# A change to a kernel

A Trainium2 kernel in raw Bass. Each change is traced through the code before it is run; then its result is given, and at the end why.

## The inputs

From the reference program:

~~~python
kernel_name = 'mk_gnn_preln_d1_gnn_r8_573406'
_drawn_inputs = setup_inputs
def setup_inputs(seed: int=0):
    np.random.seed(seed)
    _w = jnp.asarray
    def _rec_inputs():
        import jax
        import jax.numpy as jnp
        _gk = jax.random.key(seed)
        x = -0.000202 + 1 * jax.random.normal(jax.random.fold_in(_gk, 1), (6250, 128), jnp.float32)
        src = jax.random.randint(jax.random.fold_in(_gk, 2), (200000,), 0, 6250, jnp.int32)
        dst = jnp.minimum((6250 * jax.random.uniform(jax.random.fold_in(_gk, 3), (200000,)) ** 2.0).astype(jnp.int32), 49999)
        _o = jnp.argsort(dst, stable=True)
        src = src[_o]
        dst = dst[_o]
        edge_attr_128 = -5.16925e-05 + 1.00005 * jax.random.normal(jax.random.fold_in(_gk, 12), (200000, 128), jnp.float32)
        return (x, src, dst, edge_attr_128)
    x, src, dst, edge_attr_128 = _rec_inputs()
    def _L0_gnn_setup():
        import jax, jax.numpy as jnp
        import numpy as np
        C = 128
        N_NODES = 6250
        N_EDGES = 100000
        BN_EPS = 1e-05
        def batchnorm(h, w, b):
            mu = jnp.mean(h, axis=0)
            var = jnp.mean((h - mu) ** 2, axis=0)
            return (h - mu) * jax.lax.rsqrt(var + BN_EPS) * w + b
        key = jax.random.key(seed)
        ks = jax.random.split(key, 10)
        lim1 = 1.0 / np.sqrt(2 * C)
        lim2 = 1.0 / np.sqrt(2 * C)
        return {'x': jax.random.normal(ks[0], (N_NODES, C), dtype=jnp.float32), 'edge_index': jax.random.randint(ks[1], (2, N_EDGES), 0, N_NODES), 'edge_attr': jax.random.normal(ks[2], (N_EDGES, C), dtype=jnp.float32), 'u': jax.random.normal(ks[3], (256, C), dtype=jnp.float32), 'batch': jax.random.randint(ks[4], (N_NODES,), 0, 256), 'w1': jax.random.uniform(ks[5], (C, 2 * C), jnp.float32, -lim1, lim1), 'b1': jax.random.uniform(ks[6], (C,), jnp.float32, -lim1, lim1), 'bn1_w': jnp.ones((C,), jnp.float32), 'bn1_b': jnp.zeros((C,), jnp.float32), 'w2': jax.random.uniform(ks[7], (C, 2 * C), jnp.float32, -lim2, lim2), 'b2': jax.random.uniform(ks[8], (C,), jnp.float32, -lim2, lim2), 'bn2_w': jnp.ones((C,), jnp.float32), 'bn2_b': jnp.zeros((C,), jnp.float32)}
    _L0_gnn_all = _L0_gnn_setup()
    _L0_gnn_in = {k: v for k, v in _L0_gnn_all.items() if k in ('u', 'w1', 'b1', 'bn1_w', 'bn1_b', 'w2', 'b2', 'bn2_w', 'bn2_b')}
    del _L0_gnn_all
    return {'x': x, 'src': src, 'dst': dst, 'edge_attr_128': edge_attr_128, 'L0_gnn_u': _L0_gnn_in['u'], 'L0_gnn_w1': _L0_gnn_in['w1'], 'L0_gnn_b1': _L0_gnn_in['b1'], 'L0_gnn_bn1_w': _L0_gnn_in['bn1_w'], 'L0_gnn_bn1_b': _L0_gnn_in['bn1_b'], 'L0_gnn_w2': _L0_gnn_in['w2'], 'L0_gnn_b2': _L0_gnn_in['b2'], 'L0_gnn_bn2_w': _L0_gnn_in['bn2_w'], 'L0_gnn_bn2_b': _L0_gnn_in['bn2_b']}
def setup_inputs(seed=0):
    import zlib
    import numpy as np
    out = dict(_drawn_inputs(seed))
    spreads = {'L0_gnn_bn1_w': (1.0, 0.586),
     'L0_gnn_bn1_b': (0.0, 0.8),
     'L0_gnn_bn2_w': (1.0, 0.2),
     'L0_gnn_bn2_b': (0.0, 0.1)}
    factors = {'L0_gnn_b1': 8.0, 'L0_gnn_b2': 8.0}
    for name, (base, spread) in spreads.items():
        noise = np.random.default_rng([zlib.crc32(name.encode()), seed]).standard_normal(out[name].shape)
        drawn = base * np.exp(spread * noise) if base else spread * noise
        out[name] = jnp.asarray(drawn.astype(out[name].dtype))
    for name, factor in factors.items():
        out[name] = (out[name] * factor).astype(out[name].dtype)
    return out
~~~

## The kernel

This version passes the check below. Parts that the changes do not touch are left out, as marked.

~~~python
from contextlib import ExitStack
import concourse.bass as bass
from concourse import mybir
F32 = mybir.dt.float32
BF16 = mybir.dt.bfloat16
I32 = mybir.dt.int32
U32 = mybir.dt.uint32
ALU = mybir.AluOpType
ACT = mybir.ActivationFunctionType
AX_X = mybir.AxisListType.X
ds = bass.ds
P = 128
K = 4
GE = P * K
U = 12
H = 3
CU = U // H
EB = 6
NPS = 3
PU = U // 2
WIN = 48
HALF = 64
BANK = 512
LN_EPS = 1e-5
BN_EPS = 1e-5
LT = 7
ACT_TILES = 3
GAP = 20
RING = 10
EDGE_BANKS = 2
def wait(eng, sem, value):
    if isinstance(value, int) and value <= 0:
        return
    eng.wait_ge(sem, value)
def norm(it, s, unroll):
    return it + s // unroll, s % unroll
def exists(it):
    return not (isinstance(it, int) and it < 0)
def gnn_kernel(nc, x, src, dst, edge_attr, w1, b1, bn1_w, bn1_b, w2, b2, bn2_w, bn2_b, out):
    N, C = x.shape
    E = edge_attr.shape[0]
    assert C == P
    NT = -(-N // P)
    NP = NT * P
    N_LAST = N - (NT - 1) * P
    LTURNS = NT // LT
    assert LTURNS * LT == NT
    FULL = E // GE
    TURNS = FULL // U
    SHORT = FULL - TURNS * U
    assert TURNS >= 3 and SHORT == EB and FULL % H == 0
    LOOPED = TURNS * U
    TAIL_ROWS = (E - FULL * GE) // K
    assert 0 < TAIL_ROWS < P and FULL * GE + TAIL_ROWS * K == E
    GROUPS = FULL + 1
    BLK = -(-GROUPS // P)
    B_ROWS = FULL - (BLK - 1) * P
    TAIL_E = TAIL_ROWS * K
    PICKED = range(GAP + 2, LOOPED, GAP)
    REGULAR = GROUPS - len(PICKED)
    assert FULL not in PICKED and PICKED[-1] < LOOPED
    X_TILES = 2
    X_TURNS = (NT - 1) // X_TILES
    assert X_TURNS * X_TILES == NT - 1 and 1 + X_TURNS < TURNS
    def picked_to(n):
        return sum(1 for g in PICKED if g < n)
    def regular_to(n):
        return n - picked_to(n)
    def blocks_of(step):
        return [(j * NT + a, j, a) for j, g in enumerate(PICKED) for a in range(NT)
                if g - (GAP - 1) + a * (GAP - 1) // NT == step]
    def rows_of(n):
        return P if n < FULL else TAIL_ROWS
    CHUNKS = FULL // H
    SWIN = BANK
    NWIN = -(-N // SWIN)
    TABLE = max(NWIN * SWIN, N + WIN)
    PARTS = TURNS - 1
    COLS = -(-N // PARTS)
    assert PARTS <= P and PARTS * COLS <= TABLE and 2 * COLS <= GROUPS * K
    CH = BANK
    CHF = N // CH
# ... lines 83 to 85 left out
    CH_TAIL = N - CHF * CH
    assert CH_TAIL <= P
    p_dram = nc.dram_tensor("p_table", [NP, C], F32, kind="Internal").ap()
    z_dram = nc.dram_tensor("z_edges", [CHUNKS + 1, P, H * GE], F32, kind="Internal").ap()
    cnt_dram = nc.dram_tensor("counts", [PARTS * COLS], F32, kind="Internal").ap()
    inv_dram = nc.dram_tensor("inverse_counts", [PARTS * COLS], F32, kind="Internal").ap()
    base_dram = nc.dram_tensor("base_row_dram", [BLK * P], I32, kind="Internal").ap()
    with ExitStack() as ctx:
        def sb(name, shape, dt=F32):
            return ctx.enter_context(nc.sbuf_tensor(name, shape, dt))
        def sem(name):
            return ctx.enter_context(nc.semaphore(name))
        ps = ctx.enter_context(nc.psum_tensor("ps", [P, 8, BANK], F32))
# ... lines 99 to 103 left out
        iota = sb("iota", [P, SWIN])
        w1_sb = sb("w1_sb", [P, 2 * C])
        w2_sb = sb("w2_sb", [P, 2 * C])
        wT = sb("wT", [P, 4, C])
        vecs = sb("vecs", [P, 6])
        x_sb = sb("x_sb", [P, NT, C])
        hT = sb("hT", [P, NP])
        agg = sb("agg", [P, 2, TABLE])
        agg_flat = agg[:, :, :].rearrange("p a n -> p (a n)")
        node_hot = agg[:, 0, 0:RING * GE].rearrange("p (r e) -> p r e", e=GE)
        src_all = agg[:, 0, RING * GE:(RING + 2) * GE].bitcast(I32).rearrange("p (r e) -> p r e", e=GE)
        assert (RING + 2) * GE <= TABLE
        node_id = sb("node_id", [P, NT])
        src_idx = sb("src_idx", [P, GROUPS, K], I32)
        rel_dst = sb("rel_dst", [P, GROUPS, K])
        abs_dst = sb("abs_dst", [P, GROUPS, K])
        base_row = sb("base_row", [1, BLK * P], I32)
        flag = sb("flag", [1, 1], I32)
        IB = BLK * GE
        assert 5 * IB <= 2 * TABLE
        raw = [agg_flat[:, i * IB:(i + 1) * IB] for i in range(5)]
# ... lines 125 to 149 left out
        cnt_part, inv_part = [src_space[0:PARTS, i * COLS:(i + 1) * COLS] for i in range(2)]
        bn_mv = sb("bn_mv", [P, 2])
        bn_k = sb("bn_k", [P, 5])
        stats2 = sb("stats2", [P, CHF + 1, 6])
        bn2_mv = sb("bn2_mv", [P, 2])
        bn2_k = sb("bn2_k", [P, 5])
        ratio_buf = edge_buf[:, 0:U3, :]
        res_buf = edge_buf[:, U3:2 * U3, :]
        node_buf = g_buf[:, 0:U3, :]
        x_st = [e_buf[:, b:b + 2, :].rearrange("p a b -> p (a b)")[:, 0:LT * P] for b in (0, 2)]
        ln_st = g_buf[:, 0, 0:NT * 6].rearrange("p (t f) -> p t f", f=6)
        ln_mv = g_buf[:, 1, 0:NT * 2].rearrange("p (t f) -> p t f", f=2)
        rstd, ln_bias = [g_buf[:, 2, i * NT:(i + 1) * NT] for i in range(2)]
        x_cleared = sem("x_cleared")
        x_first = sem("x_first")
        x_second = sem("x_second")
        x_in = sem("x_in")
        w_in = sem("w_in")
        vec_in = sem("vec_in")
# ... lines 169 to 195 left out
        p_out = sem("p_out")
        e_in = [sem(f"e_in{h}") for h in range(2)]
        z_out = [sem(f"z_out{h}") for h in range(2)]
        g_in = [sem(f"g_in{s}") for s in range(U)]
        e_turned = sem("e_turned")
        eT_ready = sem("eT_ready")
        q_ready = sem("q_ready")
        q_saved = sem("q_saved")
        g_turned = sem("g_turned")
        picked_saved = sem("picked_saved")
        src_row_in = [sem(f"src_row_in{b}") for b in range(2)]
        src_ready = sem("src_ready")
        node_hot_ready = sem("node_hot_ready")
        node_hot_used = sem("node_hot_used")
        sums_cleared = sem("sums_cleared")
        x_again = sem("x_again")
        z_counted = sem("z_counted")
        z_saved = sem("z_saved")
        bn_step = sem("bn_step")
        late_step = sem("late_step")
# ... lines 216 to 263 left out
        def count(it, s):
            return it * U + s
        tr_bank = [ps[:, b:b + 2, :].rearrange("p a b -> p (a b)")[:, 0:LT * P] for b in (0, 4)]
        p_bank = [ps[:, b:b + 2, :].rearrange("p a b -> p (a b)")[:, 0:LT * P] for b in (2, 6)]
        edge_bank = [ps[:, b, :] for b in range(EDGE_BANKS)]
        z_bank = ps[:, 2, :]
        pick_bank = ps[:, 3, :]
        g_bank = [ps[:, 4 + b, :] for b in range(2)]
        cnt_bank = ps[:, 6, 0:WIN]
        src_bank = ps[:, 7, :]
        win_bank = [ps[:, 6 + b, :] for b in range(2)]
        iota_row = ps[:, 5, 0:WIN]
        y_bank = [ps[:, b, :] for b in range(U3)]
        turn_bank = [ps[:, U3 + b, :] for b in range(U3)]
        def edge_turns(eng, turn):
            turn(0, U)
            with eng.Fori(1, TURNS) as it:
                turn(it, U)
            turn(TURNS, SHORT)
        def scale_tiles(eng, it, tiles, scale):
            eng.wait_ge(ln_ready, it + 1)
            wait(eng, x_turned, it - 1)
            for t in tiles:
                tile = it * LT + t
                scale(x_st[it % 2][:, t * P:(t + 1) * P], x_sb[:, tile, :], rstd[:, tile:tile + 1], ln_bias[:, tile:tile + 1])
        def load_indices(eng, raw_idx, ids, landed):
            b0 = (BLK - 1) * P * GE
            eng.dma_start(raw_idx[:, 0:BLK - 1, :], ids[0:b0].rearrange("(j g e) -> g j e", g=P, e=GE)).then_inc(landed, 16)
            eng.dma_start(raw_idx[0:B_ROWS, BLK - 1, :], ids[b0:FULL * GE].rearrange("(g e) -> g e", e=GE)).then_inc(landed, 16)
            eng.dma_start(raw_idx[B_ROWS:B_ROWS + 1, BLK - 1, 0:TAIL_E],
                          ids[FULL * GE:E].rearrange("(g e) -> g e", g=1)).then_inc(landed, 16)
            eng.dma_start(raw_idx[B_ROWS:B_ROWS + 1, BLK - 1, TAIL_E:GE],
                          ids[FULL * GE:FULL * GE + GE - TAIL_E].rearrange("(g e) -> g e", g=1)).then_inc(landed, 16)
        def node_chunks(eng, step):
            for s in range(U3):
                step(0, s, CH)
            with eng.Fori(1, TURNS3) as it:
                for s in range(U3):
                    step(it, s, CH)
            step(TURNS3, 0, CH_TAIL)
        block = ctx.enter_context(nc.Block())
        @block.sync
        def _(sp):
            def load_x(t0, t1, landed):
                sp.dma_start(x_sb[:, t0:t1, :], x[t0 * P:t1 * P, :].rearrange("(t p) c -> p t c", p=P)).then_inc(landed, 16)
            last_x = NT - 1
            load_x(0, LT, x_first)
            load_x(LT, 3 * LT, x_second)
            load_x(3 * LT, last_x, x_in)
            sp.wait_ge(x_cleared, 1)
            sp.dma_start(x_sb[0:N_LAST, last_x, :], x[last_x * P:N, :]).then_inc(x_in, 16)
            sp.wait_ge(idx_cleared, 2)
            load_indices(sp, src_raw, src, src_in)
# ... lines 317 to 320 left out
            for it in range(LTURNS):
                sp.wait_ge(p_kept, it + 1)
                sp.dma_start(p_view[:, it, :, :], x_sb[:, it * LT:(it + 1) * LT, :]).then_inc(p_out, 16)
            sp.wait_ge(x_turned, LTURNS)
            def load_edges(c):
                half = c % 2
                wait(sp, e_turned, c * H - EB + H)
                sp.dma_start(e_buf[:, half * H:(half + 1) * H, :], e_full[:, c * H:(c + 1) * H, :]).then_inc(e_in[half], 16)
            def z_complete(n):
                wait(sp, z_saved, regular_to(n))
                wait(sp, picked_saved, picked_to(n))
            def store_z(c):
                half = c % 2
                z_complete(c * H + H)
                sp.dma_start(z_dram[c, :, :], z_buf[:, half * H:(half + 1) * H, :].rearrange("p a b -> p (a b)")).then_inc(z_out[half], 16)
            def load_bases():
                sp.wait_ge(base_ready, 1)
                sp.dma_start(base_dram.rearrange("(j g) -> g j", g=P), base_i[:, :], allow_slow_non_contiguous=True).then_inc(base_out, 16)
                sp.wait_ge(base_out, 16)
                sp.dma_start(base_row[:, :], base_dram.rearrange("(o g) -> o g", o=1)).then_inc(base_in, 16)
            def load_sources(j):
                n = PICKED[j]
                wait(sp, src_ready, j - 1)
                sp.dma_start(src_all[:, j % 2, :], src[n * GE:(n + 1) * GE].partition_broadcast(P)).then_inc(src_row_in[j % 2], 16)
            for c in range(CHUNKS):
                load_edges(c)
                if c == 1:
                    load_bases()
                    sp.wait_ge(idx_kept, 3 * BLK)
                    load_sources(0)
                    load_sources(1)
                for j in range(2, len(PICKED)):
                    if (PICKED[j] - GAP) // H - 4 == c:
                        load_sources(j)
                if c >= 2:
                    store_z(c - 2)
            sp.wait_ge(e_turned, FULL - H)
            sp.dma_start(e_buf[0:TAIL_ROWS, 0, :], e_tail).then_inc(e_in[0], 16)
            store_z(CHUNKS - 2)
            def store_rest():
                store_z(CHUNKS - 1)
                z_complete(GROUPS)
                sp.dma_start(z_dram[CHUNKS, :, 0:TAIL_E], z_buf[:, 0, 0:TAIL_E]).then_inc(z_out[0], 16)
            def all_z_stored():
                sp.wait_ge(z_out[0], 16 * (CHUNKS // 2 + 1))
                sp.wait_ge(z_out[1], 16 * (CHUNKS // 2))
            def load_z(it, c):
                if isinstance(it, int) and it == 0 and c == 0:
                    sp.wait_ge(e_turned, GROUPS)
                    for landed in z_out:
                        sp.wait_ge(landed, 16 * U)
                if isinstance(it, int) and it == 0 and c == 2:
                    store_rest()
                    all_z_stored()
                    sp.wait_ge(z_counted, GROUPS)
                wait(sp, lin_ready, (it - 1) * PU + -(-(c * H + H) // 2))
                sp.dma_start(zi_buf[:, c * H:(c + 1) * H, :].rearrange("p a b -> p (a b)"),
                             z_dram[ds(it * CU + c, 1), :, :].rearrange("n p f -> (n p) f")).then_inc(z_in[c], 16)
            def invert_counts():
                sp.dma_start(cnt_dram.rearrange("(o n) -> o n", o=1), agg[0:1, 1, 0:PARTS * COLS]).then_inc(cnt_out, 16)
                sp.wait_ge(cnt_out, 16)
                sp.dma_start(cnt_part, cnt_dram.rearrange("(p n) -> p n", p=PARTS)).then_inc(cnt_in, 16)
                sp.wait_ge(cnt_step, 3)
                sp.dma_start(inv_dram.rearrange("(p n) -> p n", p=PARTS), inv_part).then_inc(inv_out, 16)
            def take_inverse(n):
                sp.dma_start(agg[:, 1, ds(n * COLS, COLS)], inv_dram[ds(n * COLS, COLS)].partition_broadcast(P)).then_inc(inv_in, 16)
            def turn_c(it, groups):
                for c in range(groups // H):
                    load_z(it, c)
                    if not isinstance(it, int) and c == 0:
                        sp.wait_ge(inv_out, 16)
                        take_inverse(it - 1)
                if isinstance(it, int) and it == 0:
                    sp.wait_ge(cnt_added, GROUPS + 1)
                    invert_counts()
            def load_x_again(tile, tiles):
                sp.dma_start(x_sb[:, ds(tile, tiles), :], x[ds(tile * P, tiles * P), :].rearrange("(t p) c -> p t c", p=P)).then_inc(x_again, 16)
            def load_x_end():
                sp.dma_start(x_sb[0:N_LAST, last_x, :], x[last_x * P:N, :]).then_inc(x_again, 16)
# ... lines 400 to 432 left out
            def store_res(it, s):
                wait(sp, res_ready, it * U3 + s + 1)
                sp.dma_start(out_full[:, ds(it * U3 + s, 1), :, :].rearrange("p n t c -> p (n t) c"),
                             res_buf[:, s, :].rearrange("p (t c) -> p t c", c=C)).then_inc(res_out[s], 16)
# ... lines 437 to 471 left out
            def gather(n):
                r = regular_to(n)
                rows = rows_of(n)
                for k in range(K):
                    pool.indirect_dma_start(
                        out=g_buf[0:rows, r % U, k * C:(k + 1) * C], out_offset=None,
                        in_=p_dram[:, :],
                        in_offset=bass.IndirectOffsetOnAxis(ap=src_idx[0:rows, n, k:k + 1].bitcast(U32), axis=0),
                    ).then_inc(g_in[r % U], 16)
# ... lines 481 to 495 left out
            def line(it, q, groups, cols):
                m = it * PU + q
                for c in sorted({2 * q // H, (2 * q + groups - 1) // H}):
                    pool.wait_ge(z_in[c], 16 * (it + 1))
                wait(pool, lin_turned, m - NPS + 1)
            def line_now(it, q, groups, cols):
                f = q % NPS * 2
                pool.tensor_scalar(f_buf[:, f:f + 2, :].rearrange("p a b -> p (a b)")[:, 0:cols],
                                   zi_buf[:, 2 * q:2 * q + 2, :].rearrange("p a b -> p (a b)")[:, 0:cols],
                                   bn_k[:, 1:2], bn_k[:, 4:5], ALU.mult, ALU.add).then_inc(lin_ready, 1)
            def turn_c(it, groups):
                for q in range(groups // 2):
                    after, slot = norm(it, q + 2, PU)
                    following = (after, slot, 2, 2 * GE)
                    if isinstance(it, int) and it == TURNS and slot == SHORT // 2:
                        following = (TURNS, slot, 1, TAIL_E)
                    ends = isinstance(it, int) and it == TURNS and slot > SHORT // 2
                    if not ends:
                        line(*following)
                        line_now(*following)
# ... lines 516 to 530 left out
            def ratio(it, s, cols):
                n = it * U3 + s
                cs = ds(n * CH, cols)
                wait(pool, mean_ready, n - U3 + 1)
                pool.tensor_tensor(ratio_buf[:, s, 0:cols], agg[:, 0, cs], agg[:, 1, cs], ALU.mult).then_inc(ratio_ready, 1)
# ... lines 536 to 541 left out
        def _(pe):
# ... lines 543 to 548 left out
            def turn_indices(what, ready, value, first):
                pe.wait_ge(ready, value)
                for n in range(first, first + BLK):
                    if n >= 2:
                        pe.wait_ge(idx_kept, n - 1)
                    for k in range(K):
                        last = pe.transpose(ps[:, 7 - n % 2, k * P:(k + 1) * P], what[:, n - first, k:GE:K], ident[:, :])
                    last.then_inc(idx_turned, 1)
            pe.wait_ge(wT_ready, 2)
            def turn_x(it):
                pe.wait_ge(x_scaled, (it + 1) * ACT_TILES)
                pe.wait_ge(x_scaled2, (it + 1) * (LT - ACT_TILES))
                wait(pe, hT_kept, it - 1)
                for t in range(LT):
                    last = pe.transpose(tr_bank[it % 2][:, t * P:(t + 1) * P], x_st[it % 2][:, t * P:(t + 1) * P], ident[:, :])
                last.then_inc(x_turned, 1)
            def table(it):
                pe.wait_ge(hT_kept, it + 1)
                wait(pe, p_kept, it - 1)
                for t in range(LT):
                    tile = it * LT + t
                    last = pe.matmul(p_bank[it % 2][:, t * P:(t + 1) * P], hT[:, tile * P:(tile + 1) * P], wT[:, 0, :], start=True, stop=True)
                last.then_inc(p_product, 1)
            turn_x(0)
            for it in range(LTURNS):
                if it + 1 < LTURNS:
                    turn_x(it + 1)
                table(it)
            pe.wait_ge(p_kept, LTURNS - 1)
            turn_indices(src_f, idx_float, 1, 0)
            turn_indices(rel_f, rel_ready, BLK, BLK)
            turn_indices(dst_f, rel_ready, BLK, 2 * BLK)
            pe.wait_ge(span_step, 2)
            pe.wait_ge(idx_kept, 3 * BLK)
            pe.transpose(ps[0:1, 6, 0:P], dspan1[:, 0:1], ident[:, :]).then_inc(span_turned, 1)
            pe.wait_ge(p_kept, LTURNS)
            pe.wait_ge(flag_ready, 1)
            def turn_edges(n):
                rows = rows_of(n)
                if n % H == 0:
                    pe.wait_ge(e_in[n // H % 2], 16 * (n // EB + 1))
                wait(pe, eT_ready, n - EDGE_BANKS + 1)
                for k in range(K):
                    last = pe.transpose(edge_bank[n % EDGE_BANKS][:, k * rows:(k + 1) * rows],
                                        e_buf[0:rows, n % EB, k * C:(k + 1) * C], ident[0:rows, 0:rows])
                last.then_inc(e_turned, 1)
            def product(n):
                edges = K * rows_of(n)
                pe.wait_ge(eT_ready, n + 1)
                if n in PICKED:
                    pe.matmul(pick_bank[:, 0:edges], wT[:, 1, :], t_buf[:, n % NPS, 0:edges], start=False, stop=True).then_inc(q_ready, 1)
                else:
                    wait(pe, q_saved, regular_to(n))
                    pe.matmul(z_bank[:, 0:edges], wT[:, 1, :], t_buf[:, n % NPS, 0:edges], start=True, stop=True).then_inc(q_ready, 1)
            def turn_gathered(n):
                r = regular_to(n)
                rows = rows_of(n)
                pe.wait_ge(g_in[r % U], 16 * K * (r // U + 1))
                wait(pe, z_saved, r - 1)
                for k in range(K):
                    last = pe.transpose(g_bank[r % 2][:, k * rows:(k + 1) * rows],
                                        g_buf[0:rows, r % U, k * C:(k + 1) * C], ident[0:rows, 0:rows])
                last.then_inc(g_turned, 1)
            def pick_rows(order, j, a):
                if a == 0:
                    wait(pe, picked_saved, j)
                pe.wait_ge(node_hot_ready, order + 1)
                pe.matmul(pick_bank, x_sb[:, a, :], node_hot[:, order % RING, :],
                          start=(a == 0), stop=False).then_inc(node_hot_used, 1)
            def window_counts(n):
                rows = rows_of(n)
                pe.wait_ge(cnt_hot, n + 1)
                wait(pe, cnt_added, n + 1)
                for k in range(K):
                    last = pe.matmul(cnt_bank, ones_bf[0:rows, :], hot_bf[0:rows, n % NPS, k, :],
                                     start=(k == 0), stop=(k == K - 1))
                last.then_inc(cnt_ready, 1)
            turn_edges(0)
            for n in range(GROUPS):
# ... lines 628 to 635 left out
            pe.wait_ge(z_saved, REGULAR)
            pe.wait_ge(picked_saved, len(PICKED))
            pe.wait_ge(cnt_added, GROUPS + 1)
            pair_bank = [ps[:, 2 * b:2 * b + 2, :] for b in range(2)]
            def turn_lines(it, q, groups, rows):
                m = it * PU + q
                f = q % NPS * 2
                pe.wait_ge(lin_ready, m + 1)
                wait(pe, elu_ready, m - 2 + 1)
                for g in range(groups):
                    for k in range(K):
                        last = pe.transpose(pair_bank[q % 2][0:rows, g, k * C:(k + 1) * C],
                                            f_buf[:, f + g, k * rows:(k + 1) * rows], ident[:, :])
                last.then_inc(lin_turned, 1)
            def windows(it, q, groups, rows):
                m = it * PU + q
                pe.wait_ge(elu_ready, m + 1)
                pe.wait_ge(hot_ready, m + 1)
                wait(pe, rows_copied, m)
                for k in range(K):
                    for g in range(groups):
                        last = pe.matmul(ps[g * HALF:(g + 1) * HALF, 4, 0:C], one_hot[0:rows, q % NPS, g, k, :],
                                         m_buf[0:rows, q % NPS * 2 + g, k * C:(k + 1) * C],
                                         start=(k == 0), stop=(k == K - 1), tile_position=(0, g * HALF))
                last.then_inc(win_ready, 1)
            def turn_windows(it, q, groups):
                m = it * PU + q
                used = groups * HALF
                pe.wait_ge(rows_copied, m + 1)
                wait(pe, win_added, 2 * (m - 1))
                pe.transpose(ps[:, 6 + q % 2, 0:used], win_rows[0:used, q % 2, :], ident[0:used, 0:used]).then_inc(win_turned, 1)
            def turn_c(it, groups):
                for q in range(groups // 2):
                    turn_lines(it, q, 2, P)
                    before, slot = norm(it, q - 2, PU)
                    if exists(before):
                        windows(before, slot, 2, P)
                    before, slot = norm(it, q - 3, PU)
                    if exists(before):
                        turn_windows(before, slot, 2)
# ... lines 676 to 710 left out
            def node_product(it, s, cols):
                n = it * U3 + s
                pe.wait_ge(mean_ready, n + 1)
                wait(pe, y_kept, n - U3 + 1)
                cs = ds(n * CH, cols)
                pe.matmul(y_bank[s][:, 0:cols], wT[:, 2, :], hT[:, cs], start=True, stop=False)
                pe.matmul(y_bank[s][:, 0:cols], wT[:, 3, :], t_buf[:, s, 0:cols], start=False, stop=True).then_inc(y_ready, 1)
            def turn_nodes(it, s, cols):
                n = it * U3 + s
                pe.wait_ge(yelu_ready, n + 1)
                wait(pe, res_ready, n - U3 + 1)
                for t in range(-(-cols // P)):
                    rows = min(P, cols - t * P)
                    last = pe.transpose(turn_bank[s][0:rows, t * C:(t + 1) * C], node_buf[:, s, t * P:t * P + rows], ident[:, :])
                last.then_inc(yelu_turned, 1)
# ... lines 726 to 728 left out
        def _(act):
            act.dma_start(w1_sb[:, :], w1).then_inc(w_in, 16)
            act.dma_start(w2_sb[:, :], w2).then_inc(w_in, 16)
            def keep_indices(kept, first):
                for n in range(first, first + BLK):
                    j = n - first
                    act.wait_ge(idx_turned, n + 1)
                    size = min(P, GROUPS - j * P)
                    act.activation(kept[:, j * P:j * P + size, :].rearrange("p g k -> p k g"),
                                   ps[:, 7 - n % 2, :].rearrange("p (k g) -> p k g", k=K)[:, :, 0:size], ACT.Copy).then_inc(idx_kept, 1)
            def scale(out_, x_tile, factor, shift):
                act.activation(out_, x_tile, ACT.Identity, bias=shift, scale=factor).then_inc(x_scaled, 1)
            def keep_hT(it):
                act.wait_ge(x_turned, it + 1)
                act.activation(hT[:, it * LT * P:(it + 1) * LT * P], tr_bank[it % 2], ACT.Relu).then_inc(hT_kept, 1)
            def keep_table(it):
                act.wait_ge(p_product, it + 1)
                act.activation(x_sb[:, it * LT:(it + 1) * LT, :].rearrange("p t c -> p (t c)"), p_bank[it % 2], ACT.Copy).then_inc(p_kept, 1)
            scale_tiles(act, 0, range(ACT_TILES), scale)
            for it in range(LTURNS):
# ... lines 749 to 757 left out
            def keep_eT(n):
                edges = K * rows_of(n)
                act.wait_ge(e_turned, n + 1)
                wait(act, q_ready, n - NPS + 1)
                act.activation(t_buf[:, n % NPS, 0:edges], edge_bank[n % EDGE_BANKS][:, 0:edges], ACT.Copy).then_inc(eT_ready, 1)
            def keep_z(n):
                edges = K * rows_of(n)
                act.wait_ge(q_ready, n + 1)
                if n % H == 0:
                    wait(act, z_out[n // H % 2], 16 * (n // EB))
                wait(act, z_counted, n - EB + 1)
                bank, saved = (pick_bank, picked_saved) if n in PICKED else (z_bank, q_saved)
                act.activation(z_buf[:, n % EB, 0:edges], bank[:, 0:edges], ACT.Identity, bias=vecs[:, 5:6]).then_inc(saved, 1)
            def spread_sources(j):
                act.wait_ge(src_row_in[j % 2], 16 * (j // 2 + 1))
                wait(act, node_hot_ready, j * NT)
                act.activation(src_bank.rearrange("p (k g) -> p k g", k=K),
                               src_all[:, j % 2, :].rearrange("p (g k) -> p k g", k=K), ACT.Copy).then_inc(src_ready, 1)
            act.wait_ge(vec_in, 16 * 6)
            keep_eT(0)
            for n in range(GROUPS):
                if n + 1 < GROUPS:
                    keep_eT(n + 1)
                keep_z(n)
                for j, g in enumerate(PICKED):
                    if n == g - GAP - 1:
                        spread_sources(j)
            def exponent(it, q, groups, rows):
                m = it * PU + q
                act.wait_ge(lin_turned, m + 1)
                wait(act, win_ready, m - NPS + 1)
                f = q % NPS * 2
                b = q % 2 * 2
                act.activation(m_buf[0:rows, f:f + groups, :], ps[0:rows, b:b + groups, :], ACT.Exp,
                               bias=minus_one[0:rows, 0:1]).then_inc(exp_ready, 1)
            def copy_rows(it, q, groups):
                m = it * PU + q
                used = groups * HALF
                act.wait_ge(win_ready, m + 1)
                wait(act, win_turned, m - 2 + 1)
                act.activation(win_rows[0:used, q % 2, :], ps[0:used, 4, 0:C], ACT.Copy).then_inc(rows_copied, 1)
            def turn_c(it, groups):
                for q in range(groups // 2):
                    exponent(it, q, 2, P)
                    before, slot = norm(it, q - 2, PU)
                    if exists(before):
                        copy_rows(before, slot, 2)
# ... lines 805 to 813 left out
            with act.Else():
                def slow_group(n, rows):
                    act.wait_ge(slow_in, 16 * (n + 1))
                    act.activation(t_buf[:, 0, 0:K * rows], e_buf[:, 0, 0:K * rows], ACT.Exp,
                                   bias=bn_k[:, 3:4], scale=bn_k[:, 1:2]).then_inc(slow_exp, 1)
                    act.wait_ge(slow_turned, n + 2)
                    act.wait_ge(slow_win, n * NWIN + 1)
                    act.activation(g_buf[0:rows, 0, :], edge_bank[0][0:rows, :], ACT.Copy).then_inc(slow_edges, 1)
                act.wait_ge(slow_bias, 1)
                with act.Fori(0, FULL) as n:
                    slow_group(n, P)
                slow_group(FULL, TAIL_ROWS)
            def keep_y(it, s, cols):
                n = it * U3 + s
                act.wait_ge(y_ready, n + 1)
                act.activation(hT[:, ds(n * CH, cols)], y_bank[s][:, 0:cols], ACT.Identity, bias=vecs[:, 2:3]).then_inc(y_kept, 1)
            def node_exponent(it, s, cols):
                n = it * U3 + s
                wait(act, yelu_turned, n - U3 + 1)
                act.activation(t_buf[:, s, 0:cols], hT[:, ds(n * CH, cols)], ACT.Exp,
                               bias=bn2_k[:, 3:4], scale=bn2_k[:, 1:2]).then_inc(yexp_ready, 1)
                act.activation(node_buf[:, s, 0:cols], hT[:, ds(n * CH, cols)], ACT.Identity,
                               bias=bn2_k[:, 4:5], scale=bn2_k[:, 1:2]).then_inc(ylin_ready, 1)
# ... lines 837 to 840 left out
        def _(dve):
            def layer_statistics(it):
                for t in range(it * LT, it * LT + LT):
                    dve.bn_stats(ln_st[:, t, :], x_sb[:, t, :])
                dve.drain()
                for t in range(it * LT, it * LT + LT):
                    dve.bn_aggr(ln_mv[:, t, :], ln_st[:, t, :]).then_inc(ln_step, 1)
            def scale(out_, x_tile, factor, shift):
                dve.tensor_scalar(out_, x_tile, factor, shift, ALU.mult, ALU.add).then_inc(x_scaled2, 1)
# ... lines 850 to 872 left out
            for j in range(BLK):
                dve.tensor_scalar(rel_f[:, j, :], dst_f[:, j, :], dmin[:, j:j + 1], None, ALU.subtract).then_inc(rel_ready, 1)
            dve.tensor_copy(base_i[:, :], dmin[:, :]).then_inc(base_ready, 1)
            dve.tensor_tensor(dspan[:, :], dmax[:, :], dmin[:, :], ALU.subtract).then_inc(span_step, 1)
            dve.wait_ge(span_step, 1)
            dve.tensor_reduce(dspan1[:, :], dspan[:, :], AX_X, ALU.max).then_inc(span_step, 1)
            dve.wait_ge(span_turned, 1)
            dve.tensor_reduce(span_all[:, :], ps[0:1, 6, 0:P], AX_X, ALU.max).then_inc(span_step, 1)
            dve.wait_ge(span_step, 3)
            dve.tensor_copy(flag[:, :], span_all[:, :]).then_inc(flag_ready, 1)
            dve.wait_ge(idx_kept, 3 * BLK)
            dve.memset(agg[:, 1, :], 0.0).then_inc(cnt_added, 1)
            dve.memset(one_hot[:, :, :, :, :].rearrange("p n g k w -> p (n g k w)"), 0.0).then_inc(hot_cleared, 1)
            dve.wait_ge(hot_cleared, 1)
            dve.wait_ge(base_in, 16)
            def statistics(n):
                if n in PICKED:
                    dve.wait_ge(picked_saved, picked_to(n) + 1)
                else:
                    dve.wait_ge(z_saved, regular_to(n) + 1)
                if n >= LOOPED:
                    own = late_stats[:, 3 + 6 * (n - LOOPED):9 + 6 * (n - LOOPED)]
                else:
                    own = stats[:, n, :]
                dve.bn_stats(own, z_buf[:, n % EB, 0:K * rows_of(n)]).then_inc(z_counted, 1)
            def add_gathered(n):
                r = regular_to(n)
                edges = K * rows_of(n)
                line = z_buf[:, n % EB, 0:edges]
                dve.wait_ge(g_turned, r + 1)
                dve.wait_ge(q_saved, r + 1)
                dve.tensor_tensor(line, line, g_bank[r % 2][:, 0:edges], ALU.add).then_inc(z_saved, 1)
            def match_nodes(order, j, a):
                if a == 0:
                    dve.wait_ge(src_ready, j + 1)
                wait(dve, node_hot_used, order - RING + 1)
                dve.tensor_scalar(node_hot[:, order % RING, :], src_bank, node_id[:, a:a + 1], None, ALU.is_equal).then_inc(node_hot_ready, 1)
            def clear_sums(part):
                size = TABLE // 4
                dve.wait_ge(node_hot_used, len(PICKED) * NT)
                dve.memset(agg[:, 0, part * size:(part + 1) * size], 0.0).then_inc(sums_cleared, 1)
            def gather_looped():
                dve.wait_ge(z_counted, LOOPED)
                dve.memset(late_stats[:, 0:1], float(LOOPED * GE)).then_inc(late_step, 1)
                dve.bn_aggr(late_stats[:, 1:3], stats[:, :, :].rearrange("p n f -> p (n f)")).then_inc(late_step, 1)
                dve.wait_ge(late_step, 2)
                dve.tensor_scalar(late_stats[:, 2:3], late_stats[:, 2:3], float(LOOPED * GE), None, ALU.mult).then_inc(late_step, 1)
            def hot(matrix, n, groups, rows, columns):
                return dve.tensor_tensor(
                    matrix,
                    rel_dst[0:rows, ds(n, groups), :].rearrange("p n k -> p (n k)").unsqueeze(2).to_broadcast([rows, groups * K, WIN]),
                    columns[0:rows, :].unsqueeze(1).to_broadcast([rows, groups * K, WIN]),
                    ALU.is_equal)
            def count_hot(n):
                rows = rows_of(n)
                wait(dve, cnt_ready, n - NPS + 1)
                hot(hot_bf[0:rows, n % NPS, :, :], n, 1, rows, iota[:, 0:WIN]).then_inc(cnt_hot, 1)
            def add_counts(n):
                base = dve.value_load(base_row[0:1, n:n + 1], min_val=0, max_val=N - 1)
                dve.wait_ge(cnt_ready, n + 1)
                dve.wait_ge(cnt_added, n + 1)
                table = agg[:, 1, ds(base, WIN)]
                dve.tensor_tensor(table, table, cnt_bank, ALU.add).then_inc(cnt_added, 1)
            count_hot(0)
            for n in range(GROUPS + 1):
                if n > 0:
                    add_counts(n - 1)
                if n + 1 < GROUPS:
                    count_hot(n + 1)
                if n > 0 and n - 1 not in PICKED:
                    add_gathered(n - 1)
                for block_next in blocks_of(n + 1):
                    match_nodes(*block_next)
                if n > 0:
                    statistics(n - 1)
                if n == LOOPED + 1:
                    gather_looped()
                if LOOPED + 2 <= n < LOOPED + 6:
                    clear_sums(n - LOOPED - 2)
            def bn_scale(mv, k, weight, minus_weight, shift, first):
                dve.wait_ge(bn_step, first + 3)
                dve.tensor_tensor(k[:, 2:3], k[:, 0:1], minus_weight, ALU.mult).then_inc(bn_step, 1)
                dve.tensor_tensor(k[:, 1:2], k[:, 0:1], weight, ALU.mult).then_inc(bn_step, 1)
                dve.wait_ge(bn_step, first + 5)
                dve.scalar_tensor_tensor(out=k[:, 4:5], in0=mv[:, 0:1], scalar=k[:, 2:3], in1=shift,
                                         op0=ALU.mult, op1=ALU.add).then_inc(bn_step, 1)
            dve.tensor_scalar(bias_1[:, 0:1], vecs[:, 1:2], 1.0, None, ALU.add).then_inc(late_step, 1)
            dve.tensor_scalar(bias_1[:, 1:2], vecs[:, 4:5], 1.0, None, ALU.add).then_inc(late_step, 1)
            dve.tensor_scalar(minus_w[:, 0:1], vecs[:, 0:1], -1.0, None, ALU.mult).then_inc(late_step, 1)
            dve.tensor_scalar(minus_w[:, 1:2], vecs[:, 3:4], -1.0, None, ALU.mult).then_inc(late_step, 1)
            dve.wait_ge(late_step, 7)
            dve.wait_ge(z_counted, GROUPS)
# ... lines 965 to 968 left out
            def elu(it, q, groups, rows):
                m = it * PU + q
                f = q % NPS * 2
                b = q % 2 * 2
                edges = m_buf[0:rows, f:f + groups, :]
                dve.wait_ge(exp_ready, m + 1)
                dve.scalar_tensor_tensor(out=edges, in0=edges, scalar=1.0, in1=ps[0:rows, b:b + groups, :],
                                         op0=ALU.min, op1=ALU.max).then_inc(elu_ready, 1)
            def sum_hot(it, q, groups, rows):
                m = it * PU + q
                wait(dve, win_ready, m - NPS + 1)
                hot(one_hot[0:rows, q % NPS, 0:groups, :, 0:WIN].rearrange("p g k w -> p (g k) w"),
                    count(it, 2 * q), groups, rows, iota_row).then_inc(hot_ready, 1)
            def add_window(it, q, g):
                n = count(it, 2 * q + g)
                base = dve.value_load(base_row[0:1, ds(n, 1)], min_val=0, max_val=N - 1)
                dve.wait_ge(win_turned, it * PU + q + 1)
                wait(dve, win_added, n)
                table = agg[:, 0, ds(base, WIN)]
                dve.tensor_tensor(table, table, ps[:, 6 + q % 2, g * HALF:g * HALF + WIN], ALU.add).then_inc(win_added, 1)
            def invert_counts():
                dve.wait_ge(cnt_in, 16)
                dve.tensor_scalar(inv_part, cnt_part, 1.0, None, ALU.max).then_inc(cnt_step, 1)
                dve.wait_ge(cnt_step, 1)
                dve.reciprocal(inv_part, inv_part).then_inc(cnt_step, 1)
                dve.wait_ge(cnt_step, 2)
                dve.scalar_tensor_tensor(out=inv_part, in0=cnt_part, scalar=1.0, in1=inv_part, op0=ALU.min, op1=ALU.mult).then_inc(cnt_step, 1)
            LAG_C = 3
# ... lines 997 to 1057 left out
            def mean(it, s, cols):
                n = it * U3 + s
                dve.wait_ge(ratio_ready, n + 1)
                wait(dve, y_ready, n - U3 + 1)
                dve.scalar_tensor_tensor(out=t_buf[:, s, 0:cols], in0=agg[:, 1, ds(n * CH, cols)], scalar=0.0,
                                         in1=ratio_buf[:, s, 0:cols], op0=ALU.is_gt, op1=ALU.subtract).then_inc(mean_ready, 1)
            def node_statistics(it, s, cols):
                n = it * U3 + s
                dve.wait_ge(y_kept, n + 1)
                dve.bn_stats(stats2[:, ds(n, 1), :].rearrange("p n f -> p (n f)"), hT[:, ds(n * CH, cols)]).then_inc(y_counted, 1)
            def node_elu(it, s, cols):
                n = it * U3 + s
                line = node_buf[:, s, 0:cols]
                dve.wait_ge(ylin_ready, n + 1)
                dve.wait_ge(yexp_ready, n + 1)
                dve.scalar_tensor_tensor(out=line, in0=t_buf[:, s, 0:cols], scalar=1.0, in1=line,
                                         op0=ALU.min, op1=ALU.max).then_inc(yelu_ready, 1)
            def residual(it, s, cols):
                n = it * U3 + s
                tiles = -(-cols // P)
                rows = min(P, cols)
                dve.wait_ge(yelu_turned, n + 1)
                wait(dve, res_out[s], 16 * it)
                dve.scalar_tensor_tensor(out=res_buf[0:rows, s, 0:tiles * C], in0=turn_bank[s][0:rows, 0:tiles * C], scalar=-1.0,
                                         in1=x_sb[0:rows, ds(n * (CH // P), tiles), :].rearrange("p t c -> p (t c)"),
                                         op0=ALU.add, op1=ALU.add).then_inc(res_ready, 1)
            LAG = 2
# ... lines 1085 to 1087 left out
                def turn_nodes(it, chunks, cols):
                    for s in range(chunks):
                        first(it, s, cols)
                        before, slot = norm(it, s - LAG, U3)
                        if exists(before):
                            second(before, slot, CH)
# ... lines 1094 to 1107 left out
_INS = ["x", "src", "dst", "edge_attr_128", "L0_gnn_w1", "L0_gnn_b1", "L0_gnn_bn1_w", "L0_gnn_bn1_b",
        "L0_gnn_w2", "L0_gnn_b2", "L0_gnn_bn2_w", "L0_gnn_bn2_b"]
def kernel(**inputs):
# ... lines 1111 to 1116 left out
    for name in _INS:
        a = _np.ascontiguousarray(inputs[name])
        arrays[f"in_{name}"] = a
        args.append(nc.dram_tensor(f"in_{name}", a.shape, _mybir.dt.from_np(a.dtype), kind="ExternalInput").ap())
    shape = inputs["x"].shape
    args.append(nc.dram_tensor("out_0", shape, _mybir.dt.float32, kind="ExternalOutput").ap())
# ... lines 1123 to 1126 left out
~~~

## The check

Each version is built for the chip and then run in the instruction-level simulator with its race detector on. The run must end, and the outputs must be finite and agree with the reference within bounds. A version can fail by a data race, a semaphore race, a deadlock, NaN or inf, wrong values, a read of memory that it has not written, or a refusal by the build. The simulator fills memory that was never written with NaN and refuses most reads of bytes that still belong to an earlier tile.

## Change 1, to the kernel above

~~~diff
--- before.py
+++ after.py
@@ -3,6 +3,7 @@
 from concourse import mybir
 F32 = mybir.dt.float32
 BF16 = mybir.dt.bfloat16
+I16 = mybir.dt.int16
 I32 = mybir.dt.int32
 U32 = mybir.dt.uint32
 ALU = mybir.AluOpType
@@ -25,8 +26,8 @@
 BN_EPS = 1e-5
 LT = 7
 ACT_TILES = 3
-GAP = 20
-RING = 10
+GAP = 14
+RING = 6
 EDGE_BANKS = 2
 def wait(eng, sem, value):
     if isinstance(value, int) and value <= 0:
@@ -56,7 +57,8 @@
     BLK = -(-GROUPS // P)
     B_ROWS = FULL - (BLK - 1) * P
     TAIL_E = TAIL_ROWS * K
-    PICKED = range(GAP + 2, LOOPED, GAP)
+    SPLIT_STEPS = 2 * LTURNS
+    PICKED = range(SPLIT_STEPS + GAP, LOOPED, GAP)
     REGULAR = GROUPS - len(PICKED)
     assert FULL not in PICKED and PICKED[-1] < LOOPED
     X_TILES = 2
@@ -110,9 +112,16 @@
         hT = sb("hT", [P, NP])
         agg = sb("agg", [P, 2, TABLE])
         agg_flat = agg[:, :, :].rearrange("p a n -> p (a n)")
-        node_hot = agg[:, 0, 0:RING * GE].rearrange("p (r e) -> p r e", e=GE)
-        src_all = agg[:, 0, RING * GE:(RING + 2) * GE].bitcast(I32).rearrange("p (r e) -> p r e", e=GE)
-        assert (RING + 2) * GE <= TABLE
+        LC = LT * P
+        x_bf = x_sb[:, :, :].rearrange("p t c -> p (t c)").bitcast(BF16)
+        sums_bf = agg[:, 0, :].bitcast(BF16)
+        low_part = sums_bf[:, 0:NT * C]
+        first_parts = sums_bf[:, NT * C:NT * C + 2 * LC]
+        node_hot = sums_bf[:, NT * C + 2 * LC:NT * C + 2 * LC + RING * GE].rearrange("p (r e) -> p r e", e=GE)
+        src_from = (NT * C + 2 * LC + RING * GE) // 2
+        src_all = agg[:, 0, src_from:src_from + GE].bitcast(I32)
+        src_16 = agg[:, 0, src_from + GE:src_from + 2 * GE].bitcast(I16).rearrange("p (b e) -> p b e", e=GE)
+        assert src_from + 2 * GE <= TABLE
         node_id = sb("node_id", [P, NT])
         src_idx = sb("src_idx", [P, GROUPS, K], I32)
         rel_dst = sb("rel_dst", [P, GROUPS, K])
@@ -156,6 +165,13 @@
         ratio_buf = edge_buf[:, 0:U3, :]
         res_buf = edge_buf[:, U3:2 * U3, :]
         node_buf = g_buf[:, 0:U3, :]
+        def high_parts(i):
+            home = first_parts if i == 0 else x_bf[:, (i - 1) * 2 * LC:i * 2 * LC]
+            return home[:, 0:LC], home[:, LC:2 * LC]
+        def parts_of(a):
+            t = a % LT * P
+            high, mid = high_parts(a // LT)
+            return high[:, t:t + P], mid[:, t:t + P], low_part[:, a * P:(a + 1) * P]
         x_st = [e_buf[:, b:b + 2, :].rearrange("p a b -> p (a b)")[:, 0:LT * P] for b in (0, 2)]
         ln_st = g_buf[:, 0, 0:NT * 6].rearrange("p (t f) -> p t f", f=6)
         ln_mv = g_buf[:, 1, 0:NT * 2].rearrange("p (t f) -> p t f", f=2)
@@ -203,7 +219,11 @@
         q_saved = sem("q_saved")
         g_turned = sem("g_turned")
         picked_saved = sem("picked_saved")
-        src_row_in = [sem(f"src_row_in{b}") for b in range(2)]
+        src_row_in = sem("src_row_in")
+        high_ready = sem("high_ready")
+        mid_ready = sem("mid_ready")
+        rest_ready = sem("rest_ready")
+        low_ready = sem("low_ready")
         src_ready = sem("src_ready")
         node_hot_ready = sem("node_hot_ready")
         node_hot_used = sem("node_hot_used")
@@ -270,7 +290,6 @@
         pick_bank = ps[:, 3, :]
         g_bank = [ps[:, 4 + b, :] for b in range(2)]
         cnt_bank = ps[:, 6, 0:WIN]
-        src_bank = ps[:, 7, :]
         win_bank = [ps[:, 6 + b, :] for b in range(2)]
         iota_row = ps[:, 5, 0:WIN]
         y_bank = [ps[:, b, :] for b in range(U3)]
@@ -340,17 +359,16 @@
                 sp.dma_start(base_row[:, :], base_dram.rearrange("(o g) -> o g", o=1)).then_inc(base_in, 16)
             def load_sources(j):
                 n = PICKED[j]
-                wait(sp, src_ready, j - 1)
-                sp.dma_start(src_all[:, j % 2, :], src[n * GE:(n + 1) * GE].partition_broadcast(P)).then_inc(src_row_in[j % 2], 16)
+                wait(sp, src_ready, j)
+                sp.dma_start(src_all, src[n * GE:(n + 1) * GE].partition_broadcast(P)).then_inc(src_row_in, 16)
             for c in range(CHUNKS):
                 load_edges(c)
                 if c == 1:
                     load_bases()
                     sp.wait_ge(idx_kept, 3 * BLK)
                     load_sources(0)
-                    load_sources(1)
-                for j in range(2, len(PICKED)):
-                    if (PICKED[j] - GAP) // H - 4 == c:
+                for j in range(1, len(PICKED)):
+                    if (PICKED[j] - GAP) // H - 3 == c:
                         load_sources(j)
                 if c >= 2:
                     store_z(c - 2)
@@ -613,8 +631,11 @@
                 if a == 0:
                     wait(pe, picked_saved, j)
                 pe.wait_ge(node_hot_ready, order + 1)
-                pe.matmul(pick_bank, x_sb[:, a, :], node_hot[:, order % RING, :],
-                          start=(a == 0), stop=False).then_inc(node_hot_used, 1)
+                if order == 0:
+                    pe.wait_ge(low_ready, LTURNS)
+                for i, part in enumerate(parts_of(a)):
+                    last = pe.matmul(pick_bank, part, node_hot[:, order % RING, :], start=(a == 0 and i == 0), stop=False)
+                last.then_inc(node_hot_used, 1)
             def window_counts(n):
                 rows = rows_of(n)
                 pe.wait_ge(cnt_hot, n + 1)
@@ -769,16 +790,24 @@
                 bank, saved = (pick_bank, picked_saved) if n in PICKED else (z_bank, q_saved)
                 act.activation(z_buf[:, n % EB, 0:edges], bank[:, 0:edges], ACT.Identity, bias=vecs[:, 5:6]).then_inc(saved, 1)
             def spread_sources(j):
-                act.wait_ge(src_row_in[j % 2], 16 * (j // 2 + 1))
-                wait(act, node_hot_ready, j * NT)
-                act.activation(src_bank.rearrange("p (k g) -> p k g", k=K),
-                               src_all[:, j % 2, :].rearrange("p (g k) -> p k g", k=K), ACT.Copy).then_inc(src_ready, 1)
+                act.wait_ge(src_row_in, 16 * (j + 1))
+                wait(act, node_hot_ready, (j - 1) * NT)
+                act.activation(src_16[:, j % 2, :].rearrange("p (k g) -> p k g", k=K),
+                               src_all.rearrange("p (g k) -> p k g", k=K), ACT.Copy).then_inc(src_ready, 1)
+            def split_high(i):
+                wait(act, low_ready, i)
+                act.activation(high_parts(i)[0], x_sb[:, i * LT:(i + 1) * LT, :].rearrange("p t c -> p (t c)"), ACT.Copy).then_inc(high_ready, 1)
+            def split_mid(i):
+                act.wait_ge(rest_ready, i + 1)
+                act.activation(high_parts(i)[1], x_sb[:, i * LT:(i + 1) * LT, :].rearrange("p t c -> p (t c)"), ACT.Copy).then_inc(mid_ready, 1)
             act.wait_ge(vec_in, 16 * 6)
             keep_eT(0)
             for n in range(GROUPS):
                 if n + 1 < GROUPS:
                     keep_eT(n + 1)
                 keep_z(n)
+                if n < SPLIT_STEPS:
+                    (split_high, split_mid)[n % 2](n // 2)
                 for j, g in enumerate(PICKED):
                     if n == g - GAP - 1:
                         spread_sources(j)
@@ -906,7 +935,17 @@
                 if a == 0:
                     dve.wait_ge(src_ready, j + 1)
                 wait(dve, node_hot_used, order - RING + 1)
-                dve.tensor_scalar(node_hot[:, order % RING, :], src_bank, node_id[:, a:a + 1], None, ALU.is_equal).then_inc(node_hot_ready, 1)
+                dve.tensor_scalar(node_hot[:, order % RING, :], src_16[:, j % 2, :], node_id[:, a:a + 1], None, ALU.is_equal).then_inc(node_hot_ready, 1)
+            def split_rest(i):
+                chunk = x_sb[:, i * LT:(i + 1) * LT, :].rearrange("p t c -> p (t c)")
+                dve.wait_ge(high_ready, i + 1)
+                dve.wait_ge(p_out, 16 * LTURNS)
+                dve.tensor_tensor(chunk, chunk, high_parts(i)[0], ALU.subtract).then_inc(rest_ready, 1)
+            def split_low(i):
+                chunk = x_sb[:, i * LT:(i + 1) * LT, :].rearrange("p t c -> p (t c)")
+                dve.wait_ge(mid_ready, i + 1)
+                dve.wait_ge(rest_ready, i + 1)
+                dve.tensor_tensor(low_part[:, i * LC:(i + 1) * LC], chunk, high_parts(i)[1], ALU.subtract).then_inc(low_ready, 1)
             def clear_sums(part):
                 size = TABLE // 4
                 dve.wait_ge(node_hot_used, len(PICKED) * NT)
@@ -945,6 +984,8 @@
                     match_nodes(*block_next)
                 if n > 0:
                     statistics(n - 1)
+                if n < SPLIT_STEPS:
+                    (split_rest, split_low)[n % 2](n // 2)
                 if n == LOOPED + 1:
                     gather_looped()
                 if LOOPED + 2 <= n < LOOPED + 6:
~~~

### Trace

1. Inventory.
- `I16` is added. `GAP` goes 20 to 14 and `RING` 10 to 6. `PICKED` starts at `SPLIT_STEPS + GAP`.
- `agg[:, 0]` is laid out anew: `low_part`, `first_parts`, bf16 `node_hot`, one `src_all`, and int16 `src_16` with two slots.
- `high_parts` and `parts_of` name bf16 homes, also inside `x_sb`.
- `src_row_in` becomes one semaphore. `high_ready`, `mid_ready`, `rest_ready` and `low_ready` are new. `src_bank` (PSUM 7) goes.
- SP `load_sources` gets a new wait and a new schedule.
- PE `pick_rows` issues three bf16 matmuls per block.
- ACT spreads into `src_16` and adds `split_high` and `split_mid`.
- DVE matches from `src_16` and adds `split_rest` and `split_low`.

2. Constants. NT=49, LTURNS=7, FULL=390, LOOPED=384, GROUPS=391, SPLIT_STEPS=14. `PICKED` is 28, 42, ..., 378: 26 groups, REGULAR=365. TABLE is 6656. In bf16 elements `low_part` is 0..6272, `first_parts` 6272..8064 and `node_hot` 8064..11136. `src_from` is 5568 floats, `src_all` 5568..6080 and `src_16` 6080..6592 (1024 int16, two slots). 6592 <= 6656 holds, and nothing reaches `agg[:, 1]`, which holds the counts.

3. Does the new layout overwrite index data still in use? `raw` spans floats 0..10240 of `agg_flat`. The first ACT write is `split_high(0)` into floats 3136..4032. ACT has by then passed `e_turned`, which PE raises only after `flag_ready`. That follows `span_step` 3, so both dmin and dmax are finished. All 12 rounds of index transposes precede it as well, through `idx_turned`. The first DMA into `src_all` follows `idx_kept` 12, and its range lies inside the old `src_all` range 5120..6144. Those bytes are free.

4. Does the split destroy `x_sb` early? Chunk i's high and mid go over chunk i-1: for i=1, `x_bf[:, 0:1792]`, exactly the 896 floats of chunk 0. `split_high(1)` waits `low_ready` 1. `split_low(0)`, which raises it, waited `mid_ready` 1 and `rest_ready` 1, so `split_mid(0)` has finished reading chunk 0. At i=6 the home is chunk 5 and the wait is `low_ready` 6. Chunk 6 keeps its remainder and none of its bytes serve as a home.

5. Is the table store to `p_dram` still reading `x_sb`? `split_high(0)` only reads it. The first overwrite is `split_rest(0)`, behind `dve.wait_ge(p_out, 16 * LTURNS)`, which is all seven stores. A partial count from stores in flight together cannot reach 112. The Trainium skill (DMA page) says the full increment means all data landed, and 112 is the full sum of the printed stores. Later overwrites inherit that wait through `rest_ready` and `low_ready`.

6. Same-engine hazards. `split_low` reads what `split_rest` wrote on DVE and waits `rest_ready` i+1. `split_high(0)` reads what ACT's `keep_table` wrote. PE waits `p_kept` LTURNS before `turn_edges`, and ACT waits `e_turned`, so completion is established.

7. Do the splits deadlock? In trip n DVE does `add_counts(n-1)`, `count_hot(n+1)`, `add_gathered(n-1)`, `statistics(n-1)`, then its split. In trip n ACT does `keep_eT(n+1)`, `keep_z(n)`, then its split.
- n=0: `split_rest(0)` needs `high_ready` 1, raised after `keep_z(0)`, which needs `product(0)`. No printed wait leads from there to DVE trip 1.
- n=1: `split_low(0)` needs `mid_ready` 1, after `keep_z(1)`; that follows `q_ready` 2 and `rest_ready` 1, both reachable.
- n=6: `keep_z(6)` wants `z_out[0]` 16, which is `store_z(0)`, needing `z_saved` 3, and `z_counted` 1. Both come from earlier DVE trips.
- n=13: `split_low(6)` raises `low_ready` to 7.
PE's `window_counts(n)` needs `cnt_added` n+1, raised at the start of DVE trip n, before that trip's split. No cycle appears. PE's loop body is partly left out and is not guessed at.

8. Source rows. For j=0, `load_sources(0)` runs at c=1, `spread_sources(0)` at ACT n=13, and the first match at DVE n=14 (step 15). For j=1, SP at c=(42-14)//3-3=6 waits `src_ready` 1, from ACT n=13. That needs edges through about group 15 (chunk 5, issued) and `z_out[0]` 32 at n=12, so `store_z(2)`, issued at c=4. Progress holds. For j=25, c=118, the wait is for spread 24 at n=349; chunk 118 covers groups 354..356, and `store_z(115)` is already issued. The schedule advances by 14 groups per j, so margins repeat.

9. Buffer reuse. `src_all` is rewritten after `src_ready` reaches j, so spread j-1 has finished reading. `src_16` slot j%2 was last matched by j-2, and `wait(act, node_hot_ready, (j - 1) * NT)` covers all of its 49 blocks. `src_row_in` has one transfer outstanding at a time, because load j follows spread j-1, which waited 16*j. The count of 16*(j+1) therefore cannot mix two transfers.

10. Is `RING` = 6 too small? With 49 blocks over 13 steps, `a * 13 // 49` gives at most four per step, the last at g-1. Let o be the first order of DVE trip n. The fourth, o+3, waits `node_hot_used` o-2, so blocks through o-3 are consumed. Those belong to step n or an earlier one, matched by DVE trip n-1. Using them needs `node_hot_ready`, already raised, and `low_ready` 7, which came at trip 13, and for a group's first block also `picked_saved` j, which ACT raises at the previous picked group. No printed PE wait needs what DVE does after the matches of trip n: `cnt_added` n+1 comes earlier in that trip, and `z_saved` r-1 concerns older groups. The ring is tighter but no cycle follows.

11. Values. high is bf16(x), the remainder goes back in fp32, mid is its bf16, and low is bf16 of what remains. Three parts retain about 24 bits, and one-hot 0/1 is exact in bf16. Source ids up to 6249 fit int16 and are exact through fp32. The (g k) to (k g) reorder is unchanged. `parts_of(48)` takes t=768 of chunk 6 and `low_part` 6144..6272, matching x rows 6144 on. Its pad rows came from cleared x, hence finite.

12. PSUM. `start` is true only for a=0, i=0; later parts and the fp32 `product` accumulate over the same 512 columns. `picked_saved` j guards the bank's reuse. Each pair of matmul operands has one dtype, both in SBUF. The skill's VectorE page allows an fp32 [P, 1] scalar beside a narrower stream, and the DVE tensor inputs all start at partition 0.

13. Aftermath. `clear_sums` waits `node_hot_used` 1274 = 26*49, so PE has finished with `low_part`, `first_parts` and `node_hot`. ACT's last `src_all` read precedes the last matches by `src_ready`. `load_x_again` has callers partly left out; its hazard against PE picks existed under the same names.

14. Weighing. No certain or possible fault is established. The riskiest new access is `split_high(i)` overwriting chunk i-1 of `x_sb`; `wait(act, low_ready, i)` together with the `p_out` wait closes it. The remaining risk is in unprinted PE order and the builder's treatment of narrowing bitcasts. The forecast is a pass.

Verdict before the run: it passes the check (chance of passing: 86 in 100).

### Result

The version passed the check. It also gave the right result on a Trainium2 chip.

## Why change 1 passed

A near version deadlocked:

~~~text
DeadlockException: Deadlock detected!
simulate(): machine quiescent with 32 timeline(s) still parked — deadlock:
  core 0 I-116: parked on SemWait { wait: SyncWait { sync_type: semaphore, id: 167, ant_name: Some("z_saved"), wait_mode: sem_ge_imm, wait_value: Some(15), wait_reg: None }, receive_overhead_ns: 0 }
  core 0 I-1473: parked on SemWait { wait: SyncWait { sync_type: semaphore, id: 154, ant_name: Some("g_turned"), wait_mode: sem_ge_imm, wait_value: Some(15), wait_reg: None }, receive_overhead_ns: 8 }
[cut]
~~~

From that version to this one:

~~~diff
--- before.py
+++ after.py
@@ -29,5 +29,4 @@
 GAP = 14
 RING = 6
-PARTS_OF_P = 3
 EDGE_BANKS = 2
 def wait(eng, sem, value):
@@ -60,5 +59,5 @@
     TAIL_E = TAIL_ROWS * K
     SPLIT_STEPS = 2 * LTURNS
-    PICKED = range(SPLIT_STEPS + GAP - 2, LOOPED, GAP)
+    PICKED = range(SPLIT_STEPS + GAP, LOOPED, GAP)
     REGULAR = GROUPS - len(PICKED)
     assert FULL not in PICKED and PICKED[-1] < LOOPED
~~~

The risk is the ordering of the split against the first picked group. PE will not start block 0 before `pe.wait_ge(low_ready, LTURNS)`, and `low_ready` reaches 7 in `split_low(6)`, at the end of DVE trip 13, after that trip's matches. `PICKED = range(SPLIT_STEPS + GAP, LOOPED, GAP)` starts at 28, so block 0 is matched in DVE trip 14 (step 15). When PE sees `node_hot_ready` 1, `low_ready` is already 7.

The near version starts at 26. DVE trip 12 matches blocks 0 to 3 and trip 13 blocks 4 to 7. Block 6 waits `node_hot_used` 6 - 6 + 1 = 1, which needs PE's block 0, which needs `low_ready` 7, which DVE raises only after these matches. That cycle follows from the code.

The message, cut, names neither wait. Its `z_saved` 15 fits SP in `store_z(4)` and its `g_turned` 15 fits Pool refilling a gather slot; both are likely victims, since DVE stopped in trip 13 has added 13 groups. The deciding rule comes from the code: an engine's waits block everything later in its own stream, and the ring holds six blocks. The chip result is a correct run of the passing version.

The trace in hindsight. The outcome was reached on sound grounds. Step 10 decided it: it takes blocks four per trip against a ring of six and notes `low_ready` 7 "came at trip 13", with step 8 placing the first match at DVE trip 14. Step 14 names another access as riskiest, and the trace never says how thin the margin is: a start of 26 closes a cycle.

Step 8 is slightly off in "edges through about group 15 (chunk 5, issued)": ACT trip 13 needs `keep_eT(14)`, so group 14, chunk 4. Step 3 gives `split_high(0)` floats 3136..4032, but it writes only `high_parts(0)[0]`, floats 3136..3584; the rest of that home is written by `split_mid(0)`. Step 11 calls the split data x, but `keep_table` has already put the product from `p_bank` into `x_sb`, so the parts are those of that table. Neither slip changes the outcome.

Steps 7 and 10 rested partly on PE's left-out loop order, and step 13 on left-out `load_x_again` callers. The passing run settles these on the paths that it ran, and the doubt about the narrowing bitcasts.

To carry over. When a consumer's first use waits for preparation that the producer engine finishes in its own loop, check that this preparation precedes, in the producer's program order, the first ring-reuse wait on that consumer.
